# A change to a kernel

A Trainium2 kernel in raw Bass. Each change is traced through the code before it is run; then its result is given, and at the end why.

## The inputs

From the reference program:

~~~python
kernel_name = 'mk_decoder_preln_d2_seqx_r8_749c0c'
~~~

The reference program's inputs, by name, type and shape:

~~~text
x: float32 [4, 256, 256]
ctx_2048: float32 [4, 256, 256]
mask_BxS2_ik0: int32 [4, 256]
L0_attn_Wq: float32 [256, 32, 64]
L0_attn_bq: float32 [32, 64]
L0_attn_Wk: float32 [256, 8, 64]
L0_attn_bk: float32 [8, 64]
L0_attn_Wv: float32 [256, 8, 64]
L0_attn_bv: float32 [8, 64]
L0_attn_Wo: float32 [32, 64, 256]
L0_attn_bo: float32 [256]
L0_attn_sinks: float32 [32]
L0_xattn_Wq: float32 [256, 256]
L0_xattn_bq: float32 [256]
L0_xattn_Wk: float32 [256, 256]
L0_xattn_bk: float32 [256]
L0_xattn_Wv: float32 [256, 256]
L0_xattn_bv: float32 [256]
L0_xattn_Wo: float32 [256, 256]
L0_xattn_bo: float32 [256]
L0_xattn_ln_gamma: float32 [256]
L0_xattn_ln_beta: float32 [256]
L0_xattn_residual_scale: float32 []
L0_ffn_router_weight: float32 [8, 256]
L0_ffn_gate_up_proj: float32 [8, 352, 256]
L0_ffn_down_proj: float32 [8, 256, 176]
L0_ffn_sh_gate_w: float32 [704, 256]
L0_ffn_sh_up_w: float32 [704, 256]
L0_ffn_sh_down_w: float32 [256, 704]
L0_ffn_shared_gate_w: float32 [1, 256]
L1_attn_wq: float32 [2048, 256]
L1_attn_bq: float32 [2048]
L1_attn_wk: float32 [2048, 256]
L1_attn_bk: float32 [2048]
L1_attn_wv: float32 [2048, 256]
L1_attn_bv: float32 [2048]
L1_attn_wo: float32 [256, 2048]
L1_attn_bo: float32 [256]
L1_attn_ln_g: float32 [256]
L1_attn_ln_b: float32 [256]
L1_xattn_Wh: float32 [2, 128, 128]
L1_xattn_wg_w: float32 [256, 256]
L1_xattn_wo_w: float32 [256, 256]
L1_xattn_gn_gamma: float32 [256]
L1_xattn_gn_beta: float32 [256]
L1_ffn_W_q: float32 [256, 128]
L1_ffn_keys: float32 [2, 64, 64]
L1_ffn_down_embed: float32 [512, 256]
L1_ffn_up_embed: float32 [512, 256]
L1_ffn_gate_w: float32 [256, 1024]
L1_ffn_up_w: float32 [256, 1024]
L1_ffn_down_w: float32 [1024, 256]
~~~

## The kernel

This version passes the check below. Parts that the changes do not touch are left out, as marked.

~~~python
from contextlib import ExitStack
import numpy as np
import concourse.bass as bass
import concourse.mybir as mybir
from concourse.alu_op_type import AluOpType as ALU
F32 = mybir.dt.float32
F32R = mybir.dt.float32r
BF16 = mybir.dt.bfloat16
U32 = mybir.dt.uint32
ACT = mybir.ActivationFunctionType
AX = mybir.AxisListType
P = 128
B, S, D = 4, 256, 256
# ... lines 14 to 16 left out
NC = 512
NH2 = T // NC
LN_EPS = 1e-5
# ... lines 20 to 44 left out
class Kernel:
# ... lines 46 to 48 left out
        self.xn = self.sb(ctx, "xn", [P, NT, D])
# ... lines 50 to 58 left out
    def place(self, ctx, *groups, side=None):
        for group in groups:
            self.arrived[group] = self.nc.alloc_semaphore(name=group + "_arrived")
# ... lines 62 to 71 left out
    def sb(self, ctx, name, shape, dt=F32):
        return ctx.enter_context(self.nc.sbuf_tensor("sb_" + name, shape, dt))
    def ps(self, ctx, name, n=NC):
        return ctx.enter_context(self.nc.psum_tensor(name, [P, n], F32))
    def sem(self, name):
        s = self.nc.alloc_semaphore(name=name)
        self.sems.append(s)
        return s
# ... lines 80 to 96 left out
HALF = NT // 2
def row_stats(nc, dve, k, src, done, turn, half):
    tiles = range(half * HALF, (half + 1) * HALF)
    for t in tiles:
        nc.vector.bn_stats(k.stats[:, t, :], src[:, t, :]).then_inc(done, 1)
    dve.wait_ge(done, (turn * 2 + half) * 2 * HALF + HALF)
    for t in tiles:
        nc.vector.bn_aggr(k.mv[:, t, :], k.stats[:, t, :]).then_inc(done, 1)
def root_ready(turn, half):
    return 1 + 2 * (turn * 2 + half + 1)
def row_scale(nc, dve, k, src, dst, rstd_ready, turn, half, out_sem):
    dve.wait_ge(rstd_ready, root_ready(turn, half))
    for t in range(half * HALF, (half + 1) * HALF):
        nc.vector.tensor_scalar(dst[:, t, :], src[:, t, :], k.mv[:, t, 0:1], k.rstd[:, t:t + 1],
                                ALU.subtract, ALU.mult).then_inc(out_sem, 1)
def row_scale_by(nc, dve, k, src, by, plus, mid, dst, done, rstd_ready, turn, half, mid_sem, count, out_sem):
    tiles = range(half * HALF, (half + 1) * HALF)
    dve.wait_ge(done, (turn * 2 + half + 1) * 2 * HALF)
# ... lines 115 to 117 left out
    dve.wait_ge(rstd_ready, root_ready(turn, half))
# ... lines 119 to 122 left out
def norm_rows(nc, dve, k, src, dst, done, rstd_ready, turn, out_sem):
    for half in range(2):
        row_stats(nc, dve, k, src, done, turn, half)
    for half in range(2):
        row_scale(nc, dve, k, src, dst, rstd_ready, turn, half, out_sem)
def set_exponent(nc, k, rstd_ready):
    nc.gpsimd.memset(k.minus_half[:, :], -0.5).then_inc(rstd_ready, 1)
def inverse_root(nc, pool, k, done, rstd_ready, turn, eps=LN_EPS, halves=range(2)):
    for half in halves:
        cols = slice(half * HALF, (half + 1) * HALF)
        pool.wait_ge(done, (turn * 2 + half + 1) * 2 * HALF)
        nc.gpsimd.tensor_scalar(k.ve[:, cols], k.mv[:, cols, 1], eps, None, ALU.add).then_inc(rstd_ready, 1)
        pool.wait_ge(rstd_ready, root_ready(turn, half) - 1)
        nc.gpsimd.tensor_tensor(k.rstd[:, cols], k.ve[:, cols], k.minus_half[:, cols], ALU.pow).then_inc(rstd_ready, 1)
def turn_half(nc, pe, k, banks, xn_ready, base, turned, h):
    per = NC // P
    for t in range(per):
        pe.wait_ge(xn_ready, base + h * per + t + 1)
# ... lines 141 to 147 left out
def attention_0(nc, k, src):
    with ExitStack() as ctx:
# ... lines 150 to 155 left out
        both = parts("wo", [P, 2 * KD * D])
# ... lines 157 to 176 left out
        OT = [parts(f"OT{i}", [P, NC]) for i in range(2)]
        pS = [k.ps(ctx, f"a0_pS{i}") for i in range(A0_R)]
        pT, pO, pY, pp = (k.ps(ctx, "a0_" + n) for n in ("pT", "pO", "pY", "pp"))
        v_bank = [pT, pO]
        sem = lambda name: k.sem("a0_" + name)
        wk_in, wv_in, w_in, wo_in = sem("wk_in"), sem("wv_in"), [sem("w_in0"), sem("w_in1")], [sem("wo_in0"), sem("wo_in1")]
        first_kr, kr_in = [sem("first_kr0"), sem("first_kr1")], [sem("kr_in0"), sem("kr_in1")]
        ln, xn_ready, turned, xT_ready, x_high = sem("ln"), sem("xn_ready"), sem("turned"), sem("xT_ready"), sem("x_high")
        proj, roped, summed, k_summed = sem("proj"), sem("roped"), sem("summed"), sem("k_summed")
        valued, v_ready, ns_ready, column = sem("valued"), sem("v_ready"), sem("ns_ready"), sem("column")
        scored, maxed, probs, rec_ready, normed = (sem("scored"), sem("maxed"), sem("probs"), sem("rec_ready"),
                                                   sem("normed"))
        turnedP, PT_ready, weighed, OT_high, OT_ready = (sem("turnedP"), sem("PT_ready"), sem("weighed"), sem("OT_high"),
                                                         sem("OT_ready"))
        projected, added, bo_in, rstd_ready = sem("projected"), sem("added"), sem("bo_in"), sem("rstd_ready")
# ... lines 192 to 194 left out
        def halves(G):
# ... lines 196 to 250 left out
        def _(pool):
# ... lines 252 to 301 left out
            pool.wait_ge(xn_ready, NT)
# ... lines 303 to 320 left out
        def _(act):
            def w_to_high(G, par):
                act.wait_ge(w_in[par], halves(G))
# ... lines 324 to 326 left out
            def wo_to_high(G, par):
                act.wait_ge(wo_in[par], halves(G))
                if G < 2:
                    act.wait_ge(proj, FIRST + G * len(LATER))
                else:
                    act.wait_ge(projected, (G - 1) * NB)
# ... lines 333 to 336 left out
            for j in (0, 2, 1, 3):
                act.wait_ge(turned, (j % NH2) + 1)
                high_of(nc, part_of(k.xs[0], j), pS[j][:, :]).then_inc(x_high, 1)
            act.wait_ge(wv_in, 32)
            high_of(nc, wvs[0][:, :], wv).then_inc(wv_high, 1)
            def exps(G, b, h):
# ... lines 343 to 353 left out
                out.then_inc(probs, 1)
            def evac_PT(G, b, h):
# ... lines 356 to 358 left out
                nc.scalar.copy(PT[h], pT[:, :]).then_inc(PT_ready, 1)
            def high_OT(G, b):
                act.wait_ge(weighed, G * (2 * NB) + (2 * b + 2))
                if some(G, b, 2):
                    act.wait_ge(projected, G * NB + (b - 1))
                high_of(nc, OT[b % 2][0][:, :], pO[:, :]).then_inc(OT_high, 1)
# ... lines 365 to 394 left out
        def _(dve):
            dve.wait_ge(k.x_in, 16 * NT)
            norm_rows(nc, dve, k, k.x, k.xn, ln, rstd_ready, 0, xn_ready)
            for i, j in enumerate((0, 2, 1, 3)):
                dve.wait_ge(x_high, i + 1)
                low_of(nc, part_of(k.xs[1], j), pS[j][:, :], part_of(k.xs[0], j)).then_inc(xT_ready, 1)
# ... lines 401 to 416 left out
            def rope_queries(G, par, c):
# ... lines 418 to 422 left out
                rope(n, tq, w[par][:, A0_NQ + c % 2:A0_NQ + c % 2 + 1], c % 2 == 0, summed, half if half else None)
# ... lines 424 to 427 left out
            def sinks(G, par):
                dve.wait_ge(w_in[par], halves(G))
# ... lines 430 to 437 left out
            def maxima(G, par, b, h):
                if h == 0:
                    dve.wait_ge(scored, G * NB + (b + 1))
                if some(G, b, 1):
                    dve.wait_ge(probs, G * (A0_R * NB) + (A0_R * (b - 1) + h + 1))
# ... lines 443 to 446 left out
                for qt in range(2):
                    out = nc.vector.tensor_tensor_reduce(
                        nS[:, h, qt, 0:S], pS[h][:, qt * S:(qt + 1) * S], wmask[:, qt, :], -1.0,
                        nsink[par][:, h:h + 1], ALU.add, ALU.min, nm[b % 2][:, h, qt:qt + 1])
                out.then_inc(maxed, 1)
            def invert(G, b, p):
                dve.wait_ge(probs, G * (A0_R * NB) + (A0_R * b + 2 * p + 2))
# ... lines 454 to 457 left out
            def low_OT(G, b):
                dve.wait_ge(OT_high, G * NB + (b + 1))
                low_of(nc, OT[b % 2][1][:, :], pO[:, :], OT[b % 2][0][:, :]).then_inc(OT_ready, 1)
            def add_y(G, b):
                dve.wait_ge(projected, G * NB + (b + 1))
# ... lines 463 to 511 left out
        def _(pe):
            k.wait(pe, "ident")
            turn_rows(nc, pe, k, pS, xn_ready, 0, turned)
# ... lines 515 to 542 left out
            def scores(G, par, b):
                if G == 0 and b % 2 == 0:
                    pe.wait_ge(first_kr[b // 2], 16 * KEY_COPIES)
                if b == 0:
                    if G >= 1:
                        pe.wait_ge(kr_in[par], 16 * KEY_COPIES * ((G + 1) // 2))
                    pe.wait_ge(summed, sums_no(G, 0) + 1)
                if b == 2:
                    pe.wait_ge(summed, sums_no(G, 1) + 1)
                if some(G, b, 1):
                    pe.wait_ge(maxed, G * (A0_R * NB) + A0_R * b)
                for qt in range(2):
                    for e in range(2):
                        for h in range(A0_R):
                            strip = slice(32 * h, 32 * h + 32)
                            c = b * S + qt * P
                            out = nc.tensor.matmul(pS[h][:, qt * S:(qt + 1) * S], qT[par][e][strip, c:c + P],
# ... lines 560 to 573 left out
            def weigh(G, b, p):
                pe.wait_ge(PT_ready, G * (A0_R * NB) + (A0_R * b + 2 * p + 2))
                if p == 0 and some(G, b, 1):
                    pe.wait_ge(OT_ready, G * NB + b)
# ... lines 578 to 582 left out
            def project_out(G, par, b, qt):
                if qt == 0:
                    if b == 0:
                        pe.wait_ge(wo_split, G + 1)
                    pe.wait_ge(OT_ready, G * NB + (b + 1))
                    if some(G, b, 1):
                        pe.wait_ge(added, G * NB + b)
                for p in range(2):
                    out = split_product(nc, pY[:, qt * D:(qt + 1) * D],
                                        [g[:, p * S + qt * P:p * S + (qt + 1) * P] for g in OT[b % 2]],
                                        [g[:, p * D:(p + 1) * D] for g in wos[par]], start=(p == 0), stop=(p == 1))
                if qt == 1:
                    out.then_inc(projected, 1)
# ... lines 596 to 642 left out
                project_out(G, 1, NB - 2, qt)
            weigh(G, NB - 1, 1)
            for qt in range(2):
# ... lines 646 to 652 stand in the diff
    if begun:
        ln, rstd_ready, xn_ready = begun.ln, begun.rstd_ready, begun.xn_ready
    else:
        ln, rstd_ready, xn_ready = sem("ln"), sem("rstd_ready"), sem("xn_ready")
    def on_vector(dve):
        if begun:
            row_scale(nc, dve, k, k.x, k.xn, rstd_ready, 0, 1, xn_ready)
        else:
            norm_rows(nc, dve, k, k.x, k.xn, ln, rstd_ready, 0, xn_ready)
    def on_gpsimd(pool):
        if begun:
            inverse_root(nc, pool, k, ln, rstd_ready, 0, eps, halves=(1,))
        else:
            set_exponent(nc, k, rstd_ready)
            inverse_root(nc, pool, k, ln, rstd_ready, 0, eps)
    def on_tensor(pe):
        turn_rows(nc, pe, k, banks, xn_ready, 0, turned)
        if whole:
            pe.wait_ge(xT_ready, 4)
    high_ready, low_ready = (sem("high_ready"), sem("low_ready")) if split else (None, None)
    def part(tile, j):
        return tile[:, j // NH2, (j % NH2) * NC:(j % NH2 + 1) * NC]
    BY_HALF = (0, 2, 1, 3)
    def on_scalar(act):
        for j in BY_HALF:
            act.wait_ge(turned, (j % NH2) + 1)
            if whole:
                nc.scalar.copy(part(k.xT, j), banks[j][:, :]).then_inc(xT_ready, 1)
            if split:
                high_of(nc, part(k.xs[0], j), banks[j][:, :]).then_inc(high_ready, 1)
    def lows_on_vector(dve):
        for i, j in enumerate(BY_HALF):
            dve.wait_ge(high_ready, i + 1)
            low_of(nc, part(k.xs[1], j), part(k.xT, j) if whole else banks[j][:, :], part(k.xs[0], j))\
                .then_inc(low_ready, 1)
    if split:
        return on_vector, on_gpsimd, on_tensor, on_scalar, lows_on_vector, low_ready
    return on_vector, on_gpsimd, on_tensor, on_scalar, (ln, rstd_ready, xn_ready, xT_ready)
X0_H, X0_D = 16, 16
X0_SLOT = 32
X0_ROWS = P // X0_SLOT
X0_QUADS = X0_H // X0_ROWS
X0_PAIRS = B * X0_QUADS * 2
X0_RING = 8
X0_CLIP = 50.0
def cross_attention_0(nc, k, src):
    with ExitStack() as ctx:
# ... lines 700 to 711 left out
        v = sb("v", [P, NT, X0_H, X0_SLOT])
        PT = [sb(f"PT{i}", [P, 2, 2, S]) for i in range(X0_RING)]
        oT = [sb(f"oT{i}", [P, NC]) for i in range(2)]
        rec = sb("rec", [P, 2, X0_H])
        O = [sb(f"O{i}", [P, X0_H, X0_D]) for i in range(2)]
        OT = sb("OT", [P, 2, KD, P])
        delta = k.xn
        pS = [k.ps(ctx, f"x0_pS{i}", 2 * NC) for i in range(3)]
# ... lines 720 to 725 stand in the diff
        ones_set = sem("ones_set")
        consts, qbias_ready, keyed, k_out, valued, v_out = (sem("consts"), sem("qbias_ready"), sem("keyed"),
                                                            sem("k_out"), sem("valued"), sem("v_out"))
        proj, q_out = sem("proj"), sem("q_out")
        scored, probs, clipped, weighed = sem("scored"), sem("probs"), sem("clipped"), sem("weighed")
        oT_ready, turnedT, rec_ready, O_ready, turnedO, OT_ready = (sem("oT_ready"), sem("turnedT"), sem("rec_ready"),
                                                                    sem("O_ready"), sem("turnedO"), sem("OT_ready"))
        projected, shaped, scaled = sem("projected"), sem("shaped"), sem("scaled")
        stated, rooted, mid, summed = sem("stated"), sem("rooted"), sem("mid"), sem("summed")
# ... lines 735 to 737 left out
        def half_of(bank, i):
            return bank[:, i * S:(i + 1) * S]
        END = X0_PAIRS + 24
# ... lines 741 to 744 left out
        def _(pool):
# ... lines 746 to 748 left out
            pool.wait_ge(xn_ready, NT)
            for t in range(NT):
                nc.gpsimd.tensor_tensor(k.x[:, t, :], k.x[:, t, :], rows[:, 3, :], ALU.add).then_inc(shaped, 1)
            def root(b):
                tiles = slice(2 * b, 2 * b + 2)
                pool.wait_ge(stated, 4 * b + 4)
                nc.gpsimd.tensor_scalar(k.ve[:, tiles], k.mv[:, tiles, 1], LN_EPS, None, ALU.add).then_inc(rooted, 1)
# ... lines 756 to 763 stand in the diff
            for m in range(KD):
                for half in range(NH2):
                    act.wait_ge(keyed, 2 * m + half + 1)
                    nc.scalar.activation(kT[:, m, half * NC:(half + 1) * NC], front[2 * m + half], ACT.Identity,
                                         bias=cols[:, 2 + m:3 + m]).then_inc(k_out, 1)
            on_scalar(act)
            def queries_out(b):
# ... lines 771 to 775 left out
                for e in range(2):
                    for m in range(KD):
                        out = nc.scalar.activation(qz[b % 2][:, e, m, :], half_of(pc, m), ACT.Identity,
                                                   bias=qbias[:, e, m:m + 1], scale=hmask[:, e:e + 1])
                out.then_inc(q_out, 1)
            def exps(n):
# ... lines 782 to 784 left out
                nc.scalar.activation(PT[n % X0_RING][:, :, :, :].rearrange("p h c s -> p (h c s)"), pS[n % 3][:, :],
                                     ACT.Exp).then_inc(probs, 1)
            def evac_o(u):
                act.wait_ge(weighed, 2 * u + 2)
                if u >= 2:
                    act.wait_ge(turnedT, 2 * (u // 2))
                nc.scalar.copy(oT[u % 2][:, :], pO[:, :]).then_inc(oT_ready, 1)
            def evac_OT(b):
# ... lines 793 to 799 stand in the diff
                    exps(n)
                for b in range(B):
                    if n == 8 * b + 3 and b + 1 < B:
# ... lines 803 to 805 left out
                for u in range(2 * B):
# ... lines 807 to 809 left out
        def _(dve):
# ... lines 811 to 821 left out
            bv = rows[:, 0, :].rearrange("p (h n) -> p h n", h=X0_H)
            def values_out(b):
                dve.wait_ge(valued, b + 1)
                for kt in range(2):
                    bank = pO if b == 1 else pc
                    nc.vector.tensor_tensor(v[:, 2 * b + kt, :, 0:X0_D],
                                            half_of(bank, kt).rearrange("p (h n) -> p h n", h=X0_H),
                                            bv, ALU.add).then_inc(v_out, 1)
            def clip(n):
                b = quad(n // 2)[0]
                dve.wait_ge(probs, n + 1)
# ... lines 833 to 835 left out
                                                  bound[:, 2 * b + kt:2 * b + kt + 1], ALU.max, ALU.min)
                out.then_inc(clipped, 1)
# ... lines 838 to 844 stand in the diff
                    dve.wait_ge(turnedO, b)
                nc.vector.tensor_tensor(O[qt][:, :, :], o[:, :, 0:X0_D],
                                        rec[:, qt, :].rearrange("p (h o) -> p h o", o=1).to_broadcast([P, X0_H, X0_D]),
                                        ALU.mult).then_inc(O_ready, 1)
# ... lines 849 to 855 stand in the diff
                dve.wait_ge(scaled, b + 1)
                for t in (2 * b, 2 * b + 1):
                    nc.vector.bn_stats(k.stats[:, t, :], delta[:, t, :]).then_inc(stated, 1)
# ... lines 859 to 862 left out
                for t in (2 * b, 2 * b + 1):
                    nc.vector.scalar_tensor_tensor(out=delta[:, t, :], in0=delta[:, t, :], scalar=k.mv[:, t, 0:1],
                                                   in1=rows[:, 2, :], op0=ALU.subtract, op1=ALU.mult).then_inc(mid, 1)
            def add_normed(b):
# ... lines 867 to 869 left out
                for t in (2 * b, 2 * b + 1):
                    nc.vector.scalar_tensor_tensor(out=k.x[:, t, :], in0=delta[:, t, :], scalar=k.rstd[:, t:t + 1],
                                                   in1=k.x[:, t, :], op0=ALU.mult, op1=ALU.add).then_inc(summed, 1)
# ... lines 873 to 875 left out
            for n in range(END):
                if n < X0_PAIRS:
                    clip(n)
                for b in range(B):
# ... lines 880 to 882 left out
                        normalise(b, 0)
                    if n == 8 * b + 12:
# ... lines 885 to 893 stand in the diff
            k.wait(pe, "ctx")
            for m in range(KD):
                for half in range(NH2):
                    for d in range(KD):
                        out = nc.tensor.matmul(front[2 * m + half], w[:, 1, d, m * P:(m + 1) * P],
                                               cT[:, d, half * NC:(half + 1) * NC], start=(d == 0), stop=(d == KD - 1))
                    out.then_inc(keyed, 1)
            def project_values(b):
# ... lines 902 to 905 left out
                for kt in range(2):
                    for d in range(KD):
                        out = nc.tensor.matmul(half_of(pO if b == 1 else pc, kt),
# ... lines 909 to 915 left out
            def project_queries(b):
                if b == 0:
                    pe.wait_ge(v_out, 2)
                elif b == 1:
                    pe.wait_ge(q_out, 1)
                elif b == 2:
# ... lines 922 to 924 left out
                for m in range(KD):
                    for d in range(KD):
                        out = nc.tensor.matmul(half_of(pc, m), w[:, 0, d, m * P:(m + 1) * P],
                                               k.xT[:, d, b * S:(b + 1) * S], start=(d == 0), stop=(d == KD - 1))
                out.then_inc(proj, 1)
            def scores(Q):
# ... lines 931 to 933 left out
                if Q >= 1:
                    pe.wait_ge(probs, max(2 * Q - 1, 1))
                for kt in range(2):
                    for r in range(X0_ROWS):
                        strip = slice(r * X0_SLOT, (r + 1) * X0_SLOT)
                        at = (r % 2) * NC + kt * S
                        out = nc.tensor.matmul(pS[(2 * Q + r // 2) % 3][:, at:at + S],
# ... lines 941 to 944 left out
            def weigh(Q):
# ... lines 946 to 950 left out
                elif Q % X0_QUADS == 0:
# ... lines 952 to 961 left out
            def turn_oT(b, qt):
                if qt == 0:
# ... lines 964 to 992 stand in the diff
                if Q < X0_PAIRS // 2:
                    scores(Q)
                for b in range(B):
                    if Q == 4 * b + 6:
                        turn_oT(b, 0)
                if 0 <= Q - 2 < X0_PAIRS // 2:
                    weigh(Q - 2)
                for b in range(B):
                    if Q == 4 * b + 1 and b + 1 < B:
# ... lines 1002 to 1016 left out
def experts_0(nc, k, src):
    with ExitStack() as ctx:
# ... lines 1019 to 1041 left out
        pg = [k.ps(ctx, f"m0_pg{i}") for i in range(2)]
        pu = [k.ps(ctx, f"m0_pu{i}") for i in range(2)]
        acc = [k.ps(ctx, f"m0_acc{i}") for i in range(4)]
        table = nc.dram_tensor("m0_table", (M0_COLS, M0_PER, T), F32, kind="Internal").ap()
# ... lines 1046 to 1052 stand in the diff
        few_out, second_cw = sem("few_out"), sem("second_cw")
        logits, lg_ready, routed, gates, comb_ready = (sem("logits"), sem("lg_ready"), sem("routed"),
                                                       sem("gates"), sem("comb_ready"))
        turnedC, combT_ready, table_out = sem("turnedC"), sem("combT_ready"), sem("table_out")
# ... lines 1057 to 1061 left out
        LAST = M0_TILES - 1
        PAIRS = (M0_TILES - 3) // 2
        assert M0_TILES == 3 + 2 * PAIRS
        def tiles(eng, step):
# ... lines 1066 to 1070 left out
            step(LAST, LAST % 2)
        def early(n, count):
            return isinstance(n, int) and n < count
        def arrivals(n, par, ahead=1):
            return 16 * (n // 2 + 1 - ahead) if isinstance(n, int) else n * 8 + (16 - 16 * ahead - 8 * par)
        @block.sync
        def _(sp):
# ... lines 1078 to 1085 left out
            sp.dma_start(table, spread_rows).then_inc(table_out, 16)
            rows = table.rearrange("e g t -> (e g) t")
            def weights_of(n, par):
                sp.dma_start(cw[par][:, :], per_granule(rows, n)).then_inc(cw_in[par], 16)
            def step(n, par):
                sp.wait_ge(gu_split, n + 1)
# ... lines 1092 to 1097 stand in the diff
                    .then_inc(dn_in[par], 16)
# ... lines 1099 to 1105 stand in the diff
            step(LAST - 2, LAST % 2)
        @block.gpsimd
        def _(pool):
# ... lines 1109 to 1111 left out
        def _(act):
            def gate_up_high(n, par):
                if early(n, 2):
                    k.wait(act, "m0")
                else:
                    act.wait_ge(gu_in[par], arrivals(n, par))
                    act.wait_ge(gated, 2 * n - 2)
                high_of(nc, gus[par][0][:, :], gu[par][:, :]).then_inc(gu_high, 1)
            def down_high(n, par):
                if early(n, 2):
                    k.wait(act, "m0")
                else:
                    act.wait_ge(dn_in[par], arrivals(n, par))
                    act.wait_ge(down_done, n - 1)
# ... lines 1126 to 1138 stand in the diff
                    if not early(n, 1):
                        act.wait_ge(up_done, 2 * n + h - 1)
                    nc.scalar.activation(sg[h][:, :], pg[h][:, :], ACT.Silu).then_inc(silu_done, 1)
# ... lines 1142 to 1147 left out
        def _(dve):
            def gate_up_low(n, par):
                dve.wait_ge(gu_high, n + 1)
                low_of(nc, gus[par][1][:, :], gu[par][:, :], gus[par][0][:, :]).then_inc(gu_split, 1)
# ... lines 1152 to 1156 left out
                    dve.wait_ge(h_high, 2 * n + h + 1)
                    half = slice(h * NC, (h + 1) * NC)
                    low_of(nc, hs[par][1][:, half], hT[h][:, :], hs[par][0][:, half]).then_inc(h_split, 1)
# ... lines 1160 to 1165 stand in the diff
                .then_inc(lg_ready, 1)
            dve.wait_ge(lg_ready, 1)
            for t in range(NT):
# ... lines 1169 to 1198 left out
            def times_up(n, par):
                for h in range(2):
# ... lines 1201 to 1203 left out
                    nc.vector.tensor_tensor(hu[h][:, :], sg[h][:, :], pu[h][:, :], ALU.mult).then_inc(up_done, 1)
            def times_combine(n, par):
# ... lines 1206 to 1208 left out
                for h in range(2):
                    dve.wait_ge(up_done, 2 * n + h + 1)
                    if not early(n, 1):
                        dve.wait_ge(h_split, 2 * n + h - 1)
# ... lines 1213 to 1219 stand in the diff
                down_low(n, par)
                h_low(n, par)
            tiles(dve, step)
# ... lines 1223 to 1228 left out
        def _(pe):
            k.wait(pe, "m0")
# ... lines 1231 to 1236 left out
            def gate_up(n, par):
                pe.wait_ge(gu_split, n + 1)
                for h in range(2):
# ... lines 1240 to 1243 left out
                    for bank, off in ((pg[h], 0), (pu[h], D)):
# ... lines 1245 to 1274 left out
            gate_up(LAST, LAST % 2)
            down(LAST - 1, 1 - LAST % 2)
            down(LAST, LAST % 2, last=True)
def attention_1(nc, k, src):
    with ExitStack() as ctx:
# ... lines 1280 to 1306 left out
        OT = [parts(f"OT{i}", [P, 2 * P]) for i in range(2)]
        pp = [k.ps(ctx, f"a1_pp{i}") for i in range(2)]
        pS = [k.ps(ctx, f"a1_pS{i}") for i in range(2)]
# ... lines 1310 to 1312 left out
        turn_banks = [pS[0], pS[1], pT, pO[0]]
        sem = lambda name: k.sem("a1_" + name)
# ... lines 1315 to 1319 left out
        ln, rstd_ready, centred, xn_ready = sem("ln"), sem("rstd_ready"), sem("centred"), sem("xn_ready")
# ... lines 1321 to 1324 left out
        scored, maxed, probs, turnedP, PT_ready = (sem("scored"), sem("maxed"), sem("probs"),
                                                   sem("turnedP"), sem("PT_ready"))
        weighed, rec_ready = sem("weighed"), sem("rec_ready")
        OT_ready, projected, added = sem("OT_ready"), sem("projected"), sem("added")
# ... lines 1329 to 1344 left out
        def more(H, n):
            return not isinstance(H, int) or H + n < A1_H
        def before(H, c, n):
            return isinstance(H, int) and A1_U * H + c < n
        def w_arrived(eng, H, par):
            if isinstance(H, int):
# ... lines 1351 to 1354 left out
        def wo_arrived(eng, H, par):
            if not isinstance(H, int):
                eng.wait_ge(wo_in[par], H * 8 + 8 * par)
            elif H >= 1:
# ... lines 1359 to 1367 left out
        def _(sp):
            sp.dma_start(wo[1][:, :], src["a1_wo"][1]).then_inc(wo_in[1], 16)
            def of_head(tile, name, h):
                part = src[name][h] if isinstance(h, int) else src[name][bass.ds(h, 1)].rearrange("g p n -> p (g n)")
# ... lines 1372 to 1393 left out
        def _(pool):
            set_exponent(nc, k, rstd_ready)
            exponents = k.minus_half[:, :].rearrange("p (a n) -> p a n", a=2)
            for half in range(2):
                cols = slice(half * HALF, (half + 1) * HALF)
                pool.wait_ge(ln, (half + 1) * 2 * HALF)
                nc.gpsimd.tensor_scalar(spread2[:, 0, cols], k.mv[:, cols, 1], LN_EPS, None, ALU.add)
                nc.gpsimd.tensor_scalar(spread2[:, 1, cols], k.mv[:, cols, 1], 1.0 + LN_EPS, LN_EPS * LN_EPS,
                                        ALU.mult, ALU.add).then_inc(rstd_ready, 1)
                pool.wait_ge(rstd_ready, root_ready(0, half) - 1)
                nc.gpsimd.tensor_tensor(root2[:, :, cols], spread2[:, :, cols], exponents, ALU.pow).then_inc(rstd_ready, 1)
# ... lines 1405 to 1439 left out
        def _(act):
# ... lines 1441 to 1447 left out
            def wo_to_high(H, par):
                wo_arrived(act, H, par)
                if not (isinstance(H, int) and H < 2):
                    act.wait_ge(projected, (H - 1) * A1_U)
# ... lines 1452 to 1477 left out
            def step(H, par, first=False, last=False, drain=False):
                for b in range(A1_U if not drain else 1):
# ... lines 1480 to 1485 left out
                    if not drain:
# ... lines 1487 to 1491 left out
                        nc.scalar.activation(Pm[b % 2][:, P:3 * P], nS[b % 2][:, P:3 * P], ACT.Exp,
                                             bias=nm[b % 2][:, 1:2], scale=-1.0, accum_out=den[b][:, 1:2])\
                            .then_inc(probs, 1)
# ... lines 1495 to 1505 left out
                    if exists(H, b, 1, first, drain):
                        h, u, _ = after(H, b, 1)
                        act.wait_ge(weighed, h * A1_U + (u + 1))
                        high_of(nc, OT[u % 2][0][:, :], pO[u % 2][:, 0:2 * P]).then_inc(OT_high, 1)
# ... lines 1510 to 1515 left out
        def _(dve):
# ... lines 1517 to 1519 left out
            for half in range(2):
                dve.wait_ge(ln, (half + 1) * 2 * HALF)
# ... lines 1522 to 1524 left out
            for half in range(2):
                cols = slice(half * HALF, (half + 1) * HALF)
                dve.wait_ge(rstd_ready, root_ready(0, half))
                dve.wait_ge(centred, (half + 1) * HALF)
# ... lines 1529 to 1531 left out
                for t in range(half * HALF, (half + 1) * HALF):
                    nc.vector.scalar_tensor_tensor(out=k.xn[:, t, :], in0=k.xn[:, t, :], scalar=root2[:, 1, t:t + 1],
                                                   in1=rows[:, 1, :], op0=ALU.mult, op1=ALU.add).then_inc(xn_ready, 1)
# ... lines 1535 to 1546 left out
            def maxima(H, b):
                dve.wait_ge(scored, H * A1_U + (b + 1))
                if not before(H, b, 2):
                    dve.wait_ge(probs, H * A1_U + (b - 1))
                dve.sem_inc(gate, 1)
# ... lines 1552 to 1566 left out
            def invert(H, u):
                dve.wait_ge(probs, H * A1_U + (u + 1))
# ... lines 1569 to 1571 left out
            def add_y(H, u):
                dve.wait_ge(projected, H * A1_U + (u + 1))
# ... lines 1574 to 1581 left out
            def low_OT(H, u):
                dve.wait_ge(OT_high, H * A1_U + (u + 1))
                low_of(nc, OT[u % 2][1][:, :], pO[u % 2][:, 0:2 * P], OT[u % 2][0][:, :]).then_inc(OT_ready, 1)
# ... lines 1585 to 1615 left out
        def _(pe):
# ... lines 1617 to 1652 left out
            def turn_P(H, u):
                pe.wait_ge(probs, H * A1_U + (u + 1))
# ... lines 1655 to 1659 left out
            def weigh(H, par, u):
                pe.wait_ge(PT_ready, H * A1_U + (u + 1))
                pe.wait_ge(v_ready, H * 2 + (u + 1 - 2 * par))
                if not before(H, u, 2):
                    pe.wait_ge(OT_ready, H * A1_U + (u - 1))
# ... lines 1665 to 1669 left out
            def project_out(H, par, u):
                pe.wait_ge(OT_ready, H * A1_U + (u + 1))
# ... lines 1672 to 1678 left out
                out.then_inc(projected, 1)
# ... lines 1680 to 1704 left out
def retention_1(nc, k, src):
    with ExitStack() as ctx:
# ... lines 1707 to 1720 left out
        sem = lambda name: k.sem("x1_" + name)
        on_vector, on_gpsimd, on_tensor, on_scalar, (ln, rstd_ready, _, _) = \
            norm_and_turn(nc, k, ctx, "x1", bb)
        filled, moved, ones_set = sem("filled"), sem("moved"), sem("ones_set")
        scored, raw_ready, A_ready, weighed, O_ready = (sem("scored"), sem("raw_ready"), sem("A_ready"),
                                                        sem("weighed"), sem("O_ready"))
# ... lines 1727 to 1729 left out
        projected, added = sem("projected"), sem("added")
        following = k.norm_of_f1
# ... lines 1732 to 1735 left out
        def _(pool):
# ... lines 1737 to 1739 left out
            pool.sem_inc(following.rstd_ready, 1)
            inverse_root(nc, pool, k, following.ln, following.rstd_ready, 0, halves=(0,))
        @block.scalar
        def _(act):
# ... lines 1744 to 1765 left out
            for half in range(2):
                for h in range(X1_H):
                    act.wait_ge(weighed, X1_H * half + h + 1)
                    nc.scalar.copy(O[:, half * HALF:(half + 1) * HALF, h * P:(h + 1) * P],
                                   ba[X1_H * half + h][:, :].rearrange("p (t n) -> p t n", t=HALF)).then_inc(O_ready, 1)
            for g in (2, 3):
                move_gate(g)
            for j in (0, 2, 1, 3):
                act.wait_ge(turned, (j % NH2) + 1)
                nc.scalar.copy(k.xT[:, j // NH2, (j % NH2) * NC:(j % NH2 + 1) * NC], bb[j][:, :]).then_inc(mT_ready, 1)
        @block.vector
        def _(dve):
# ... lines 1778 to 1793 left out
            dve.wait_ge(shaped, 2 * HALF)
            dve.wait_ge(O_ready, 2)
# ... lines 1796 to 1798 left out
            dve.wait_ge(O_ready, 4)
# ... lines 1800 to 1803 left out
            for n, t in enumerate(range(HALF, NT)):
                dve.wait_ge(shifted, n + 1)
                nc.vector.tensor_tensor(k.xn[:, t, :], k.xn[:, t, :], W[:, t, :], ALU.mult).then_inc(mixed, 1)
            def add(g):
                dve.wait_ge(projected, g + 1)
# ... lines 1809 to 1820 left out
            dve.wait_ge(following.ln, 4 * HALF)
        @block.tensor
        def _(pe):
# ... lines 1824 to 1886 left out
            for g in range(4):
                if g % 2 == 0:
                    turn_half(nc, pe, k, bb, mixed, 0, turned, g // 2)
                    pe.wait_ge(mT_ready, g + 2)
                    pe.wait_ge(O_ready, 4)
# ... lines 1892 to 1896 left out
                out.then_inc(projected, 1)
F1_GT, F1_ET = 1024 // P, 512 // P
F1_KEYS, F1_TOP, F1_E, F1_R = 64, 8, 512, 64
def memory_1(nc, k, src, out_rows):
    with ExitStack() as ctx:
# ... lines 1902 to 1934 left out
        pg = [k.ps(ctx, f"f1_pg{i}") for i in range(2)]
        pu = [k.ps(ctx, f"f1_pu{i}") for i in range(2)]
        acc = [k.ps(ctx, f"f1_acc{i}") for i in range(4)]
        sem = lambda name: k.sem("f1_" + name)
# ... lines 1939 to 1944 left out
        kept, summed, stored = sem("kept"), sem("summed"), sem("stored")
# ... lines 1946 to 1996 left out
        def _(act):
# ... lines 1998 to 2016 left out
            for n in range(TILES):
# ... lines 2018 to 2024 left out
                for h in range(2):
# ... lines 2026 to 2029 left out
                    nc.scalar.activation(sg[h][:, :], pg[h][:, :], ACT.Silu).then_inc(silu_done, 1)
# ... lines 2031 to 2035 left out
        def _(dve):
# ... lines 2037 to 2045 left out
            def tile_of(n, between=lambda part: None):
                between(0)
                for h in range(2):
# ... lines 2049 to 2052 left out
                    nc.vector.tensor_tensor(hT[h][:, :], sg[h][:, :], pu[h][:, :], ALU.mult).then_inc(h_ready, 1)
# ... lines 2054 to 2171 left out
            for a in range(4):
                dve.wait_ge(summed, a + 1)
# ... lines 2174 to 2177 left out
        def _(pe):
# ... lines 2179 to 2188 left out
            def gate_up(n, halves=range(2)):
                pe.wait_ge(w_split, n + 1)
                for h in halves:
                    if n >= 1:
                        pe.wait_ge(h_ready, 2 * n + h - 1)
                    for bank, off in ((pg[h], 0), (pu[h], D)):
# ... lines 2195 to 2200 left out
                    if n >= F1_GT:
# ... lines 2202 to 2204 left out
                        for t in range(4):
                            out = nc.tensor.transpose(pu[h][:, t * P:(t + 1) * P],
                                                      PW[:, 4 * h + t, e * P:(e + 1) * P], k.tile["ident"][:, :])
                    out.then_inc(gated, 1)
            def down(n):
                for h in range(2):
# ... lines 2211 to 2213 left out
                    for t in range(h * NT // 2, (h + 1) * NT // 2):
# ... lines 2215 to 2218 left out
                        if n == TILES - 1 and t % 2 == 1:
                            out.then_inc(summed, 1)
# ... lines 2221 to 2239 left out
def program(nc, src, out):
    with ExitStack() as ctx:
        k = Kernel(nc, ctx)
        k.x_in = k.sem("x_in")
        first_layer = ctx.enter_context(ExitStack())
# ... lines 2245 to 2250 stand in the diff
        k.clear_semaphores()
        attention_1(nc, k, src)
        k.norm_of_f1 = BegunNorm(k, "f1")
        retention_1(nc, k, src)
        memory_1(nc, k, src, out)
def layouts(a):
# ... lines 2257 to 2268 left out
    out["a0_mask"] = np.where(far, MASKED, 0.0).astype(f).reshape(2, P, S).transpose(1, 0, 2).copy()
# ... lines 2270 to 2285 left out
    both = lambda v: np.broadcast_to(np.asarray(v), (P, v.shape[-1]))
# ... lines 2287 to 2296 left out
    out["x0_mask"] = a["mask_BxS2_ik0"].reshape(B, 2, P).transpose(2, 0, 1).reshape(P, NT)
# ... lines 2298 to 2344 left out
def kernel(**inputs):
# ... lines 2346 to 2349 left out
    src = {n: nc.dram_tensor(n, v.shape, mybir.dt.from_np(v.dtype), kind="ExternalInput").ap()
# ... lines 2351 to 2354 left out
    return got.results[0]["out"].reshape(B, S, D)
~~~

## The check

Each version is built for the chip and then run in the instruction-level simulator with its race detector on. The run must end, and the outputs must be finite and agree with the reference within bounds. A version can fail by a data race, a semaphore race, a deadlock, NaN or inf, wrong values, a read of memory that it has not written, or a refusal by the build. The simulator fills memory that was never written with NaN and refuses most reads of bytes that still belong to an earlier tile.

## Change 1, to the kernel above

~~~diff
--- before.py
+++ after.py
@@ -646,7 +646,8 @@
                 project_out(G, 1, NB - 1, qt)
 class BegunNorm:
     def __init__(self, k, tag):
-        self.ln, self.rstd_ready, self.xn_ready = (k.sem(f"{tag}_{name}") for name in ("ln", "rstd_ready", "xn_ready"))
+        sem = lambda name: k.nc.alloc_semaphore(name=f"{tag}_{name}")
+        self.ln, self.rstd_ready, self.xn_ready = sem("ln"), sem("rstd_ready"), sem("xn_ready")
 def norm_and_turn(nc, k, ctx, tag, banks, eps=LN_EPS, split=False, whole=True, begun=None):
     sem = lambda name: k.sem(f"{tag}_{name}")
     turned, xT_ready = sem("turned"), sem("xT_ready")
@@ -720,6 +721,14 @@
         pO = k.ps(ctx, "x0_pO")
         pc = k.ps(ctx, "x0_pc")
         front = [pS[i // 2][:, (i % 2) * NC:(i % 2 + 1) * NC] for i in range(4)]
+        following = k.norm_of_m0
+        LAST = B - 1
+        def bank_of_turned(b, qt):
+            return front[qt] if b == LAST else pc
+        def bank_of_O(b):
+            return front[2] if b == LAST else pc
+        def bank_of_out(b, qt):
+            return half_of(front[3] if b == LAST else pc, qt)
         sem = lambda name: k.sem("x0_" + name)
         on_vector, on_gpsimd, on_tensor, on_scalar, (ln, rstd_ready, xn_ready, xT_ready) = \
             norm_and_turn(nc, k, ctx, "x0", front)
@@ -756,8 +765,11 @@
                 pool.wait_ge(rooted, 2 * b + 1)
                 nc.gpsimd.tensor_tensor(k.rstd[:, tiles], k.ve[:, tiles], k.minus_half[:, tiles], ALU.pow)\
                     .then_inc(rooted, 1)
+            pool.sem_inc(following.rstd_ready, 1)
             for b in range(B):
                 root(b)
+                if b == 1:
+                    inverse_root(nc, pool, k, following.ln, following.rstd_ready, 0, halves=(0,))
         @block.scalar
         def _(act):
             k.wait(act, "x0")
@@ -793,7 +805,12 @@
                 act.wait_ge(turnedO, b + 1)
                 if b >= 1:
                     act.wait_ge(projected, b)
-                nc.scalar.copy(OT[:, :, :, :].rearrange("p t c q -> p (t c q)"), pc[:, :]).then_inc(OT_ready, 1)
+                if b < LAST:
+                    nc.scalar.copy(OT[:, :, :, :].rearrange("p t c q -> p (t c q)"), pc[:, :]).then_inc(OT_ready, 1)
+                    return
+                for qt in range(2):
+                    act.wait_ge(turnedO, b + 1 + qt)
+                    nc.scalar.copy(OT[:, qt, :, :].rearrange("p c q -> p (c q)"), half_of(bank_of_O(b), qt)).then_inc(OT_ready, 1)
             queries_out(0)
             for n in range(END):
                 if n < X0_PAIRS:
@@ -838,7 +855,7 @@
             def normalise(b, qt):
                 j = 2 * b + qt
                 dve.wait_ge(turnedT, j + 1)
-                o = pc[:, :].rearrange("p (h n) -> p h n", h=X0_H)
+                o = bank_of_turned(b, qt)[:, :].rearrange("p (h n) -> p h n", h=X0_H)
                 nc.vector.reciprocal(rec[:, qt, :], o[:, :, X0_D]).then_inc(rec_ready, 1)
                 dve.wait_ge(rec_ready, j + 1)
                 if b >= 1:
@@ -849,7 +866,9 @@
             def delta_stats(b):
                 dve.wait_ge(projected, b + 1)
                 for qt in range(2):
-                    out = nc.vector.scalar_tensor_tensor(out=delta[:, 2 * b + qt, :], in0=half_of(pc, qt),
+                    if b == LAST:
+                        dve.wait_ge(projected, b + 1 + qt)
+                    out = nc.vector.scalar_tensor_tensor(out=delta[:, 2 * b + qt, :], in0=bank_of_out(b, qt),
                                                          scalar=rs[:, 0:1], in1=scaled_bo[:, :],
                                                          op0=ALU.mult, op1=ALU.add)
                 out.then_inc(scaled, 1)
@@ -885,9 +904,16 @@
                         normalise(b, 1)
                     if n == 8 * b + 16:
                         delta_stats(b)
-                    if n == 8 * b + 18:
+                    if n == 8 * b + 18 and b != LAST - 1 or n == 8 * b + 21 and b == LAST - 1:
                         add_normed(b)
+                if n == 28:
+                    dve.wait_ge(summed, HALF)
+                    row_stats(nc, dve, k, k.x, following.ln, 0, 0)
+                if n == 31:
+                    row_scale(nc, dve, k, k.x, k.xn, following.rstd_ready, 0, 0, following.xn_ready)
             dve.wait_ge(summed, NT)
+            row_stats(nc, dve, k, k.x, following.ln, 0, 1)
+            dve.wait_ge(following.ln, 4 * HALF)
         @block.tensor
         def _(pe):
             k.wait(pe, "x0")
@@ -964,29 +990,39 @@
                     pe.wait_ge(oT_ready, 2 * b + 2)
                     if b <= 1:
                         pe.wait_ge(q_out, b + 3)
-                    else:
+                    elif b < LAST:
                         pe.wait_ge(scaled, b)
-                else:
+                    if b == LAST:
+                        pe.wait_ge(probs, X0_PAIRS)
+                elif b < LAST:
                     pe.wait_ge(O_ready, 2 * b + 1)
                 for q in range(X0_QUADS):
-                    out = nc.tensor.transpose(pc[:, q * P:(q + 1) * P],
+                    out = nc.tensor.transpose(bank_of_turned(b, qt)[:, q * P:(q + 1) * P],
                                               oT[q // 2][:, (q % 2) * S + qt * P:(q % 2) * S + (qt + 1) * P],
                                               k.tile["ident"][:, :])
                 out.then_inc(turnedT, 1)
             def turn_O(b):
-                pe.wait_ge(O_ready, 2 * b + 2)
+                pe.wait_ge(O_ready, 2 * b + (1 if b == LAST else 2))
                 for qt in range(2):
+                    if b == LAST and qt == 1:
+                        pe.wait_ge(O_ready, 2 * b + 2)
                     for c in range(KD):
-                        out = nc.tensor.transpose(pc[:, (2 * qt + c) * P:(2 * qt + c + 1) * P],
+                        out = nc.tensor.transpose(bank_of_O(b)[:, (2 * qt + c) * P:(2 * qt + c + 1) * P],
                                                   O[qt][:, c * 8:(c + 1) * 8, :].rearrange("p h n -> p (h n)"),
                                                   k.tile["ident"][:, :])
+                    if b == LAST and qt == 0:
+                        out.then_inc(turnedO, 1)
                 out.then_inc(turnedO, 1)
             def project_out(b):
                 pe.wait_ge(OT_ready, b + 1)
                 for qt in range(2):
+                    if b == LAST and qt == 1:
+                        pe.wait_ge(OT_ready, b + 2)
                     for c in range(KD):
-                        out = nc.tensor.matmul(half_of(pc, qt), OT[:, qt, c, :], w[:, 3, c, :],
+                        out = nc.tensor.matmul(bank_of_out(b, qt), OT[:, qt, c, :], w[:, 3, c, :],
                                                start=(c == 0), stop=(c == KD - 1))
+                    if b == LAST and qt == 0:
+                        out.then_inc(projected, 1)
                 out.then_inc(projected, 1)
             project_queries(0)
             for Q in range(END // 2):
@@ -1046,7 +1082,7 @@
         few = nc.dram_tensor("m0_few", (M0_COLS, T), F32, kind="Internal").ap()
         sem = lambda name: k.sem("m0_" + name)
         on_vector, on_gpsimd, on_tensor, on_scalar, lows_on_vector, x_split = \
-            norm_and_turn(nc, k, ctx, "m0", [pg[0], pg[1], pu[0], pu[1]], split=True)
+            norm_and_turn(nc, k, ctx, "m0", [pg[0], pg[1], pu[0], pu[1]], split=True, begun=k.norm_of_m0)
         zero_set = sem("zero_set")
         gu_in, dn_in = [sem(f"gu_in{i}") for i in range(2)], [sem(f"dn_in{i}") for i in range(2)]
         cw_in = [sem(f"cw_in{i}") for i in range(2)]
@@ -1092,6 +1128,7 @@
                 sp.dma_start(gu[par][:, :], src["m0_gu"][bass.ds(n + 2, 1)].rearrange("g p n -> p (g n)"))\
                     .then_inc(gu_in[par], 16)
                 sp.wait_ge(h_ready, 2 * n + 2)
+                sp.wait_ge(table_out, 16)
                 weights_of(n + 2, par)
                 sp.wait_ge(dn_split, n + 1)
                 sp.dma_start(dn[par][:, :], src["m0_dn"][bass.ds(n + 2, 1)].rearrange("g p n -> p (g n)"))\
@@ -1099,7 +1136,6 @@
             def per_granule(rows, n):
                 g = rows[bass.ds(n * (P // M0_GRAN), P // M0_GRAN)]
                 return g.rearrange("(g o) t -> g o t", o=1).to_broadcast([P // M0_GRAN, M0_GRAN, T])
-            sp.wait_ge(table_out, 16)
             with sp.Fori(0, PAIRS) as i:
                 for s in range(2):
                     step(i * 2 + s, s)
@@ -1126,13 +1162,14 @@
                 high_of(nc, dns[par][0][:, :], dn[par][:, :]).then_inc(dn_high, 1)
             gate_up_high(0, 0)
             on_scalar(act)
+            gate_up_high(1, 1)
             act.wait_ge(gates, 1)
             nc.scalar.activation(eg[:, :, :], gap[:, :, :], ACT.Exp).then_inc(gates, 1)
             for h in range(2):
                 act.wait_ge(turnedC, 1)
                 nc.scalar.copy(combT[:, h * NC:(h + 1) * NC], acc[1 + h][0:M0_COLS, :]).then_inc(combT_ready, 1)
             def step(n, par):
-                if not (isinstance(n, int) and n == LAST):
+                if not (isinstance(n, int) and n in (0, LAST)):
                     gate_up_high(n + 1, 1 - par)
                 for h in range(2):
                     act.wait_ge(gated, 2 * n + h + 1)
@@ -1160,6 +1197,7 @@
             on_vector(dve)
             gate_up_low(0, 0)
             lows_on_vector(dve)
+            gate_up_low(1, 1)
             k.wait(dve, "m0")
             dve.wait_ge(logits, 1)
             nc.vector.tensor_copy(lg[:, :, :], acc[0][:, 0:NT * (M0_E + 1)].rearrange("p (t e) -> p t e", t=NT))\
@@ -1213,7 +1251,7 @@
                     nc.vector.tensor_tensor(hT[h][:, :], hu[h][:, :], cw[par][:, h * NC:(h + 1) * NC],
                                             ALU.mult).then_inc(h_ready, 1)
             def step(n, par):
-                if not (isinstance(n, int) and n == LAST):
+                if not (isinstance(n, int) and n in (0, LAST)):
                     gate_up_low(n + 1, 1 - par)
                 times_up(n, par)
                 times_combine(n, par)
@@ -2245,6 +2283,7 @@
         k.place(first_layer, "a0", "x0", "m0", side="right")
         attention_0(nc, k, src)
         k.place(ctx, "a1", "x1", "f1")
+        k.norm_of_m0 = BegunNorm(k, "m0")
         cross_attention_0(nc, k, src)
         experts_0(nc, k, src)
         first_layer.close()
~~~

### Trace

1. The hunks, in order.
 - `BegunNorm`: three semaphores come from `alloc_semaphore`, outside `k.sems`.
 - x0 banks: `front[0]`, `front[1]` for turned oT, `front[2]` for turned O and `front[3]` for the output, all for `b == LAST` (3).
 - x0 pool: `sem_inc` of `following.rstd_ready`; `inverse_root` half 0 after `root(1)`.
 - x0 scalar: `evac_OT(3)` becomes two copies.
 - x0 vector: new operands in `normalise` and `delta_stats`; `add_normed(2)` moves from n=34 to n=37; `row_stats` at n=28 and at the end; `row_scale` at n=31.
 - x0 tensor: new waits and extra increments of `turnedO` and `projected`.
 - m0: `begun=k.norm_of_m0`; the `table_out` wait moves into `step`; `gate_up_high(1,1)` and `gate_up_low(1,1)` are hoisted.
 - `program`: creates `k.norm_of_m0`.

2. Constants. T = 1024, NT = 8, HALF = 4, `X0_PAIRS` = 4·4·2 = 32, `END` = 56. Each `pS` is 1024 fp32 columns, hence two 2 KiB banks. `front[0]`, `front[1]` are the two banks of pS[0], and `front[2]`, `front[3]` those of pS[1]. Six banks plus pO and pc make eight; no PSUM is added.

3. Semaphore lifetime. Does a clear strike the m0 semaphores between x0 and m0? The printed `k.clear_semaphores()` comes after `first_layer.close()`, later than both users, and the three are not in `k.sems`. They replace three that m0 used to make, under the same names, and the begun branch makes none. The body of `clear_semaphores` is left out; nothing printed reuses these three.

4. `ln` counts. Half 0: four `bn_stats` give 4, the wait is 0·8+4 = 4, and four `bn_aggr` give 8. Half 1: stats give 12, the wait is 8+4 = 12, and aggr gives 16. x0 ends on `following.ln, 4 * HALF` = 16, and m0's `inverse_root` half 1 waits for 16. These agree.

5. `rstd_ready` counts. `sem_inc` gives 1, the add 2, the wait is `root_ready(0,0)-1` = 2, and the pow gives 3; `row_scale` half 0 waits for 3. In m0 the add gives 4, the wait is 4, the pow gives 5, and `row_scale` half 1 waits for 5. `xn_ready` reaches 4 in x0 and 8 in m0. `set_exponent` is skipped in m0, but x0's unbegun norm wrote `k.minus_half` already.

6. Does `row_stats` at n=28 overwrite live statistics? `add_normed(0)` runs at n=18 and `add_normed(1)` at n=26, giving `summed` = 4, which is what `dve.wait_ge(summed, HALF)` asks. Those adds consumed `k.rstd` of tiles 0 to 3, which needed the pool's roots from `k.mv`. So tiles 0 to 3 of `mv`, `ve`, `rstd` and `delta` are finished with, and `k.x` is final there. The n=31 write of `k.xn` tiles 0 to 3 comes after the last delta read of those tiles. Batches 2 and 3 use tiles 4 to 7. The final `row_stats` follows `summed, NT`. Closed.

7. Can the pool and Vector deadlock? The pool sits at `ln >= 8` after `root(1)`; Vector delivers that at n=28 before needing batch 2's root, because `delta_stats(2)` comes at n=32. At n=31 Vector waits for the pool, which has all its inputs. No cycle.

8. Last batch, turned oT. Pair 30 uses pS[0] and pair 31 pS[1]. `pe.wait_ge(probs, X0_PAIRS)` means that every exp has read its scores before `front` is reused. `turn_oT(3,1)` drops the `O_ready` wait, but writes `front[1]` while Vector's `normalise(3,0)` reads `front[0]`: different banks. It also drops the `scaled` wait, yet no longer touches pc. Safe.

9. Last batch, counts. `turnedO` is 3 before, 4 after qt=0 and 5 after qt=1; `act.wait_ge(turnedO, b + 1 + qt)` asks 4 and 5. `OT_ready` goes 3, 4, 5 against waits 4 and 5. `projected` goes to 4 and 5 against `b + 1 + qt`. `O_ready` 7 and 8 are asked one by one. Values and byte ranges are right.

10. Is the split safe by bank? For qt=0, `turn_O(3)` writes `front[2]` columns 0 to 255 and posts `turnedO` = 4. Scalar may then run `nc.scalar.copy(OT[:, qt, :, :]..., half_of(bank_of_O(b), qt))`, reading those columns. PE meanwhile waits only for
 `pe.wait_ge(O_ready, 2 * b + 2)`
 which Vector's `normalise(3,1)` posts, and then writes columns 256 to 511 of the same `front[2]`. That Vector work waits for `turnedT`, `rec_ready` and `turnedO, b` = 3, none of which implies that the Scalar copy has finished. So a Scalar read and a TensorE write of one 2 KiB bank, all four quadrants, have no order. On the Trainium skill's PSUM page, two different engines in one bank and quadrant collide even at disjoint columns, and the hardware neither stalls nor arbitrates.

11. Could something printed order them anyway? Scalar's half-0 copy posts `OT_ready` = 4, which PE reads only in `project_out(3)`, after `turn_O(3)` has issued both halves. The reverse order, PE's second write before Scalar's first read, would need `turnedO` = 5, but the first copy waits for 4. The order is missing both ways. Before the change the single copy waited for the one `turnedO` increment, after both halves.

12. `front[3]` has the same shape. PE writes half 0 and posts `projected` = 4, and Vector reads `bank_of_out(3, 0)`. PE writes half 1 after `OT_ready` = 5, which needs Scalar's second copy and not Vector's read. Vector read and PE write of one bank are again unordered.

13. m0, hoisted tile 1. `gate_up_high(1,1)` takes the `early` path, waits for the "m0" arrivals and posts `gu_high` = 2; `gate_up_low(1,1)` waits for 2 and posts `gu_split` = 2. `step(0)` skips the pair, so tile 1 is split once. Scalar reaches it after `on_scalar`, which needs nothing from the hoisted Vector line. The SP load into `gu[1]` waits for `gu_split` = 2. Closed.

14. `table_out`. The wait stands directly before `weights_of(n + 2, par)`, the read of `table`, and only the independent gate/up load precedes it. The semaphore receives one 16, so later trips pass. Closed.

15. Weighing. Counts, begun norm and m0 reordering hold. The fault met first is the `front[2]` bank shared by the Scalar copy of half 0 and PE's transposes of half 1, with `front[3]` repeating it for Vector. The bytes are disjoint, so values would agree if only bytes were compared, which leaves some chance of passing. By the bank rule the forecast is a PSUM bank conflict with nothing to order it.

Verdict before the run: it fails with a data race (chance of passing: 32 in 100).

### Result

The version failed with a data race.

~~~text
PsumBankConflict: PSUM bank conflict (core 0): PE WRITE(x0_pS1) and the earlier Activation READ(x0_pS1) both use PSUM bank 2, partitions 0-31, and nothing orders them: the earlier instruction is Activation instruction #506 and engine PE is only synchronized with Activation instructions through #505.
Prior Instruction I-5546 : ACT TensorCopy wait:S[x0_turnedO]>=4 out=[dt.float32@sb_x0_OT_set:[[512, 128], [1, 256]]] in=[dt.float32@x0_pS1_set:[[1024, 128], [1, 256]]]  update:S[x0_OT_ready]++1
Current Instruction I-6286 :  PE Matmult wait:S[x0_O_ready]>=8 out=[dt.float32@x0_pS1_set+256:[[1024, 128], [1, 128]]] in=[dt.float32@sb_ident_set:[[128, 128], [1, 128]], dt.float32@sb_x0_O1_set:[[256, 128], [1, 128]]] start_tensor_calc=True stop_tensor_calc=True is_transpose=True tile_size=(128, 128) tile_position=(0, 0) 
~~~

## Trying a fix

Step 10 found it: x0_pS1's bank 2 is `front[2]`; Activation #506 is its half-0 copy, waiting for x0_turnedO>=4. PE's transpose at +256 waits only for x0_O_ready>=8 and knows Activation through #505. Step 12's `front[3]` repeats it; each half needs its own bank.

~~~diff
--- before.py
+++ after.py
@@ -726,8 +726,9 @@
         def bank_of_turned(b, qt):
             return front[qt] if b == LAST else pc
-        def bank_of_O(b):
-            return front[2] if b == LAST else pc
+        tail = [pS[2][:, i * NC:(i + 1) * NC] for i in range(2)]
+        def bank_of_O(b, qt):
+            return (front[2], tail[0])[qt] if b == LAST else pc
         def bank_of_out(b, qt):
-            return half_of(front[3] if b == LAST else pc, qt)
+            return half_of((front[3], tail[1])[qt] if b == LAST else pc, qt)
         sem = lambda name: k.sem("x0_" + name)
         on_vector, on_gpsimd, on_tensor, on_scalar, (ln, rstd_ready, xn_ready, xT_ready) = \
@@ -811,5 +812,5 @@
                 for qt in range(2):
                     act.wait_ge(turnedO, b + 1 + qt)
-                    nc.scalar.copy(OT[:, qt, :, :].rearrange("p c q -> p (c q)"), half_of(bank_of_O(b), qt)).then_inc(OT_ready, 1)
+                    nc.scalar.copy(OT[:, qt, :, :].rearrange("p c q -> p (c q)"), half_of(bank_of_O(b, qt), qt)).then_inc(OT_ready, 1)
             queries_out(0)
             for n in range(END):
@@ -1008,5 +1009,5 @@
                         pe.wait_ge(O_ready, 2 * b + 2)
                     for c in range(KD):
-                        out = nc.tensor.transpose(bank_of_O(b)[:, (2 * qt + c) * P:(2 * qt + c + 1) * P],
+                        out = nc.tensor.transpose(bank_of_O(b, qt)[:, (2 * qt + c) * P:(2 * qt + c + 1) * P],
                                                   O[qt][:, c * 8:(c + 1) * 8, :].rearrange("p h n -> p (h n)"),
                                                   k.tile["ident"][:, :])
~~~

The second halves move to the two banks of `pS[2]`, already allocated. Pair 29 is its last score user, and `pe.wait_ge(probs, X0_PAIRS)` puts every exp read before the new PE writes. `front[2]`, `front[3]`, `tail[0]` and `tail[1]` then each have one writer phase and one reader. No count, column range or PSUM total changes. The remaining risk is a fault further on, in the last batch or in the reordered start of m0, which this stop may have hidden. Chance of passing: 84 in 100.

The patched version passed the check.

The passing run confirms the moved halves and shows no further fault in the checked program; the patched version was not run on a chip. The patch cures the fault by giving each half its own bank, adds no wait, and gives up no part of the change. The `tail[1]` edit, for the likeness at `front[3]`, was not tested alone, and no run reported that conflict. The words "each half needs its own bank" above are too strict: a PE wait for the consumer's read of the first half, before PE writes the second, would order the pair too.

## Why change 1 failed

The deciding rule is by bank and quadrant, not by bytes: the message names bank 2 and partitions 0-31 for accesses to disjoint columns, and the Trainium skill's PSUM page agrees.

A run on a chip could be harmed: by that page, overlapping accesses raise `PSUM_COLLISION` at disjoint columns and mostly give a reader wrong data. Actual overlap was not run.

The trace in hindsight. The forecast was right. Step 10 decided it, naming the exact pair and wait, and step 11 showed that no `OT_ready` wait closes it.

Step 8 has one false attribution: of `turn_oT(3,1)` it says "It also drops the `scaled` wait". That wait stands under `qt == 0`, so `turn_oT(3,0)` drops it; the `qt == 1` call drops only `O_ready`. Its conclusion holds.

Step 12's second fault, Vector's read of `front[3]` against PE's half 1, is sound by the code, but no run reported it. The patched version lacks it, because half 1 goes to `tail[1]`.

Step 3 leaned on the left-out body of `clear_semaphores`. Step 11's order of `turn_O` and `project_out` follows from printed waits: `project_out(3)` waits for `OT_ready` = 4, which needs the first `turnedO` increment of `turn_O(3)`. The patched version's pass supports the conclusions of steps 3 to 7, 13 and 14 for the simulator only.

To carry over. When a handoff through one PSUM bank is split into halves with an increment each, check that something orders the producer's write of the second half and the consumer's read of the first, whichever comes first, or that the halves lie in different banks or different quadrants; disjoint columns are not enough.
